# A change to a kernel

A Trainium2 kernel in raw Bass. Each change is traced through the code before it is run; then its result is given, and at the end why.

## The inputs

The reference program's inputs, by name, type and shape:

~~~text
x: float32 [2, 256, 256]
ctx_1024: float32 [2, 4096, 256]
mask_1x1xSxS2_bk1: bool [1, 1, 256, 4096]
L0_xattn_w_q: float32 [256, 256]
L0_xattn_b_q: float32 [256]
L0_xattn_w_k: float32 [256, 256]
L0_xattn_b_k: float32 [256]
L0_xattn_w_v: float32 [256, 256]
L0_xattn_b_v: float32 [256]
L0_xattn_w_o: float32 [256, 256]
L0_xattn_b_o: float32 [256]
L0_attn_Wq: float32 [256, 256]
L0_attn_Wk: float32 [256, 256]
L0_attn_Wv: float32 [512, 256]
L0_attn_Wg: float32 [512, 256]
L0_attn_Wo: float32 [256, 512]
L0_attn_gnorm_w: float32 [128]
L0_ffn_gate_w: float32 [256, 8]
L0_ffn_gate_b: float32 [8]
L0_ffn_expert_w: float32 [8, 256, 256]
L0_ffn_expert_b: float32 [8, 256]
~~~

## The kernel

This version passes the check below. Parts that the changes do not touch are left out, as marked.

~~~python
from contextlib import ExitStack, contextmanager
import numpy as np
import concourse.bass as bass
from concourse import mybir
F32 = mybir.dt.float32
BF16 = mybir.dt.bfloat16
I32 = mybir.dt.int32
F32R = mybir.dt.float32r
U8 = mybir.dt.uint8
U16 = mybir.dt.uint16
ALU = mybir.AluOpType
ACT = mybir.ActivationFunctionType
AXX = mybir.AxisListType.X
AXXY = mybir.AxisListType.XY
P = 128
NB = 2
NQ = 256
D = 256
# ... lines 19 to 21 left out
QT = NQ // P
TT = NB * QT
KIN = D // P
KB = 7
CH = KB * P
HC = CH // 2
G = 4
# ... lines 29 to 31 left out
PADV = 32
# ... lines 33 to 40 left out
MROW = NPROD * DK
COLS = 32
KROWS = MROW + 4
# ... lines 44 to 49 left out
NE = 8
# ... lines 51 to 85 left out
    GENERAL_RING += [("m", m) for m in TILES_AT[n_]]
A0, QB, S0, OB, XB = 0, 2, 4, 6, 7
XN_BANKS = (XB, S0)
XB_USES = [("rows", 0)]
for n_ in range(NU):
    XB_USES += [("out", OUT_AT[n_])] if n_ in OUT_AT else []
    XB_USES += [("rows", ROWS_AT[n_])] if n_ in ROWS_AT else []
XB_USES += [("out", STAGES - 1)]
XB_AT = {what: n for n, what in enumerate(XB_USES)}
# ... lines 95 to 104 stand in the diff
       "prob_ready": 2 * NU, "prob_used": NU, "outT_ready": STAGES, "out_turned": STAGES, "scaled": STAGES,
       "combined": STAGES, "hide_ready": 1, "pad_taken": 1, "masks_loaded": 32, "ctx_loaded0": 16, "ctx_loaded1": 16,
       "mrows_loaded0": 8 * STAGES, "mrows_loaded1": 8 * STAGES,
       "k_stacked0": 96, "k_stacked1": 96, "k_stacked2": 96, "k_stacked3": 96,
       "dve_chain": DVE_CHAIN}
LOOP_ONLY = ("diff_ready", "alpha_ready", "scaled", "hide_ready", "pad_taken", "masks_loaded")
TURNS = [("at", 0), ("at", 1), ("n2", 0), ("n2", 1), ("at", 2), ("at", 3), ("qk", 0), ("n2", 2), ("qk", 1),
         ("n2", 3), ("qk", 2), ("qk", 3), ("y", 0), ("y", 1), ("n3", 0), ("n3", 1),
         ("y", 2), ("y", 3), ("w", 0), ("n3", 2), ("n3", 3), ("w", 2)]
# ... lines 114 to 117 left out
TB, SIDE = 0, 2
AT_BANKS = (0, 1, 5, 6)
TWO_BANKS = 6
def turn_bank(kind, t):
    n = TURN_AT[kind, t]
    return OTHER_BANK.get((kind, t), TB) if n >= TWO_BANKS else n % 2
def side_bank(kind, t):
    return {("ro", 1): RET_BANKS[0], ("ro", 3): RET_BANKS[3]}.get((kind, t), SIDE)
PAIR_BANKS = (5, 6, 1, 7)
LONE = 4
RET_BANKS = (1, 7, 3, 4)
OTHER_BANK = {("y", 1): RET_BANKS[1], ("n3", 1): RET_BANKS[1], ("y", 3): RET_BANKS[2], ("n3", 3): RET_BANKS[2]}
def ret_place(t, h):
    first = (t % QT * 2 + h % 2) * RDV
    return RET_BANKS[t // QT * 2 + h // 2], slice(first, first + RDV)
class Chunk:
    def __init__(self, sems, it, loop):
        self.sems, self.it, self.loop = sems, it, loop
# ... lines 136 to 165 left out
def build(nc, a):
    with ExitStack() as ctx:
        place = {}
        def sb(name, shape, dt=F32):
            place[name] = nc.sbuf_base
            return ctx.enter_context(nc.sbuf_tensor(name, shape, dt))
# ... lines 172 to 178 left out
        x_in = sb("x_in", [P, TT, D])
        xbo = sb("xbo", [P, TT, D])
        xn = sb("xn", [P, TT, D])
        xnT = sb("xnT", [P, KIN, TT * P])
        wq = sb("wq", [P, KIN, D])
        wk = sb("wk", [P, KIN, D])
        wv = sb("wv", [P, KIN, D])
        wo = sb("wo", [P, KIN, D])
        bq = sb("bq", [P, KIN])
        bq4 = sb("bq4", [P, KIN])
        bk = sb("bk", [P, KIN])
        bv = sb("bv", [P, KIN])
        bo_row = sb("bo_row", [P, D])
        w_late = sb("w_late", [P, KIN * (2 * D + 2 * NV) + (NV // P) * D])
        gn = sb("gn", [P, 1])
        rope = sb("rope", [P, 2, QT, RDK // 2])
# ... lines 195 to 201 stand in the diff
        signs = sb("signs", [P, 2], BF16)
        minus = sb("minus", [P, 1])
        limit = sb("limit", [1, 1])
        early_sums = sb("early_sums", [P, 3])
        odd_row = sb("odd_row", [1, 512])
        any_odd = sb("any_odd", [1, 1])
        flags = sb("flags", [P, NBLK])
        wnd = sb("wnd", [1, 12, NCH])
        first_of = sb("first_of", [1, NCH])
# ... lines 211 to 218 left out
        x1 = mask_room[:, 0:TT * D].rearrange("p (t c) -> p t c", t=TT)
        x2 = mask_room[:, TT * D:2 * TT * D].rearrange("p (t c) -> p t c", t=TT)
# ... lines 221 to 239 left out
        mpart = sb("mpart", [P, 2, QT, 4, G], BF16)
        mrows = sb("mrows", [4 * G, 2, NQ], BF16)
        acc = sb("acc", [P, STAGES, TILES, E1])
        rsum = sb("rsum", [P, STAGES, TILES])
        stats = sb("stats", [P, TT, 6])
        moments = sb("moments", [P, TT, 2])
        glog = sb("glog", [P, TT, NE])
        gexp = sb("gexp", [P, TT, NE])
        nwts = sb("nwts", [P, TT, NE])
# ... lines 249 to 255 stand in the diff
        kpart_room = kpart[:, :, :, :].rearrange("p f c k -> p (f c k)")
        qparts = [room[:, 0:3 * TT * P // 2].bitcast(BF16).rearrange("p (c t) -> p c t", c=3)
                  for room in (xbo[:, :, :].rearrange("p t c -> p (t c)"), acc[:, :, :, :].rearrange("p s i e -> p (s i e)"))]
        q_rest = prob[:, :, :].rearrange("p a b -> p (a b)")[:, (PROBS - 2) * 2 * NQ:].rearrange("p (n q) -> p n q", n=NB * KIN)
        w_ret = w_late[:, 0:KIN * (2 * D + 2 * NV)].rearrange("p (c n) -> p c n", c=KIN)
        w_reto = w_late[:, KIN * (2 * D + 2 * NV):].rearrange("p (c n) -> p c n", c=NV // P)
        half = NKEY // 4
        sums = w_late[:, 0:half].bitcast(U16)
        sums2 = w_late[:, half:half + half // 2].bitcast(U16)
# ... lines 265 to 273 left out
        w_exp = [ctx_room[:, 0:NE * D].rearrange("p (e n) -> p e n", e=NE),
                 kpart_room[:, 0:2 * NE * D].bitcast(F32).rearrange("p (e n) -> p e n", e=NE)]
        ret_cols = KIN * (2 * D + 2 * NV)
        ret_high = sb_over("kstack", 0, "ret_high", [P, KIN, 2 * D + 2 * NV])
        ret_low = sb_over("w_late", 0, "ret_low", [P, KIN, 2 * D + 2 * NV])
        exp_high = sb_over("kstack", 4 * ret_cols, "exp_high", [P, KIN, NE, D])
        exp_low = [sb_over(of, 0, f"exp_low_{of}", [P, NE, D]) for of in ("ctxT", "kpart")]
        gate_parts = sb("gate_parts", [P, KIN, 2, NE], F32R)
# ... lines 282 to 296 left out
        at_tok = late2[:, 0:TT * D].rearrange("p (t c) -> p t c", t=TT)
        y_tok = late2[:, 1024:1024 + TT * NV].rearrange("p (t c) -> p t c", t=TT)
        bank = ctx.enter_context(nc.psum_tensor("bank", [P, 8, 512], F32))
        xbank_b = bank[:, XB, :].bitcast(BF16)
        names = """rows_of_one rows_begun rows_copied x_loaded x_second index_loaded wk_loaded wq_loaded wv_loaded w_loaded wo_loaded late_loaded const_ready ident_ready ones_ready
# ... lines 302 to 305 left out
            sq_ready y_ready var_ready root_ready side_ready side_taken neg_max exp_ready w_ready pair_ready pair_read
            dve_post out_written settled windows_added ret_loaded experts_loaded split high_taken""".split()
# ... lines 308 to 310 left out
        only = Chunk({n: sem(n) for n in [*(n for n in PER if n not in LOOP_ONLY), *("first_k_" + n for n in ("hi", "taken", "mid", "cut"))]}, 0, False)
# ... lines 312 to 326 left out
        def _(sp):
            def load_x(b, loaded):
                tiles = slice(QT * b, QT * b + QT)
# ... lines 330 to 334 left out
            load_ctx(0, slice(0, HC), s["ctx_half"])
            load_x(0, s["x_loaded"])
            load_ctx(0, slice(HC, CH), only["ctx_loaded0"])
# ... lines 338 to 347 left out
            def stack_edges(n, loaded):
                b, f = divmod(n, KIN)
                sp.dma_start(kstack[MROW:KROWS, b, f * HF:(f + 1) * HF, :], edge[:, :].unsqueeze(1).to_broadcast([KROWS - MROW, HF, CH])
# ... lines 351 to 360 left out
            def load_rows(c, st):
                b, g = divmod(st, NG)
                sp.wait_ge(*c.at("mrows_ready", st + 1))
                sp.dma_start(qstack[MROW:KROWS, G * g:G * g + G, b, :], mrows[:, st % 2, :]).then_inc(c[f"mrows_loaded{st % 2}"], 16)
            def late_weights():
                sp.dma_start(w_ret[:, :, :], a["w_ret"].rearrange("(c p) n -> p c n", p=P)).then_inc(s["ret_loaded"], 16)
                sp.dma_start(w_reto[:, :, :], a["w_reto"].rearrange("(c p) n -> p c n", p=P)).then_inc(s["late_loaded"], 16)
            def late_constants():
                sp.dma_start(bo_row[:, :], a["bo"].rearrange("(a n) -> a n", a=1).to_broadcast([P, D])).then_inc(s["w_loaded"], 16)
# ... lines 370 to 376 stand in the diff
                sp.dma_start(gb_row[:, :], a["gb"].rearrange("(a n) -> a n", a=1).to_broadcast([P, NE])).then_inc(s["late_loaded"], 16)
            def late_experts():
                sp.dma_start(w_exp[0], a["w_exp"][:, 0:P, :].rearrange("e p n -> p e n")).then_inc(s["experts_loaded"], 16)
                sp.dma_start(w_exp[1], a["w_exp"][:, P:2 * P, :].rearrange("e p n -> p e n")).then_inc(s["experts_loaded"], 16)
            def write_out():
                for t in range(TT):
                    sp.wait_ge(s["pair_read"], NE * (t + 1))
                    sp.wait_ge(s["side_taken"], SIDE_AT["bias", t // QT] + 1)
                    sp.dma_start(a["out"][t * P:(t + 1) * P, :], x_in[:, t, :]).then_inc(s["out_written"], 16)
# ... lines 386 to 398 left out
            load_ctx(1, slice(0, CH), only["ctx_loaded1"])
# ... lines 400 to 457 left out
        def _(pool):
# ... lines 459 to 468 left out
            pool.memset(edge[0:1, :], 0.0).then_inc(s["edge_ready"], 1)
            pool.wait_ge(s["edge_ready"], 2)
            pool.memset(kstack[MROW:KROWS, 0, 0:HF, :].rearrange("r h k -> r (h k)").bitcast(F32), TWO_ONES).then_inc(s["ones_ready"], 1)
            pool.wait_ge(s["ones_ready"], 1)
            def root(n, width, first=0):
                pool.wait_ge(s["var_ready"], n + 1)
                some = slice(first, first + width)
                pool.tensor_tensor(nw[:, 3, some], nw[:, 0, some], halves[:, 0:width], ALU.pow).then_inc(s["root_ready"], 1)
            def late_roots():
# ... lines 478 to 483 stand in the diff
            root(1, QT)
            pool.wait_ge(s["xn_ready"], TT)
            def scan():
                for t in range(QT):
                    pool.wait_ge(mask_loaded[t], 16)
                pool.tensor_copy(shown_late[:, :, :], mask_all[:, :, (FIRST + 1) * P:NKEY]).then_inc(s["odd_ready"], 1)
                pool.tensor_copy(hidden_early[:, :], mask_all[:, 1, EARLY // 2:EARLY]).then_inc(s["odd_ready"], 1)
            def keys_cut(c, n):
                f = n % KIN
# ... lines 493 to 504 left out
                pool.tensor_tensor(full, full, kpart[:, f, 0, :], ALU.subtract).then_inc(c["k_rest"], 1)
# ... lines 506 to 512 left out
                pool.tensor_tensor(kpart[:, f, 2, :], full, kpart[:, f, 1, :], ALU.subtract).then_inc(c["k_cut"], 1)
            def queries_cut(n):
# ... lines 515 to 519 left out
                pool.tensor_tensor(full, full, part[:, 0, :], ALU.subtract).then_inc(s["q_rest_mid"], 1)
# ... lines 521 to 523 left out
                pool.tensor_tensor(part[:, 2, :], full, part[:, 1, :], ALU.subtract).then_inc(s["q_cut"], 1)
# ... lines 525 to 536 left out
            def hide_all(c):
# ... lines 538 to 542 left out
                for kt in range(KB):
                    keys = slice(kt * P, (kt + 1) * P)
                    if kt < W0_OWN:
                        pool.tensor_scalar(hide_q[:, :, keys], mask_q[:, :, keys], HIDDEN, None, ALU.mult)
                        ins = pool.tensor_scalar(hide_k[:, kt, :], mask_k[:, kt, :], HIDDEN, None, ALU.mult)
                    else:
                        pool.tensor_scalar(hide_q[:, :, keys], mask_q[:, :, keys], pad[:, 0:1], HIDDEN, ALU.add, ALU.mult)
                        ins = pool.tensor_scalar(hide_k[:, kt, :], mask_k[:, kt, :], pad[:, 0:1], HIDDEN, ALU.add, ALU.mult)
# ... lines 551 to 559 left out
            def split_late(after):
                pool.wait_ge(s["ret_loaded"], 16)
                pool.tensor_copy(ret_high[:, :, :], w_ret[:, :, :]).then_inc(s["split"], 1)
                pool.wait_ge(s["split"], 1)
                def ret_rest(c):
                    pool.tensor_tensor(ret_low[:, c, :], w_ret[:, c, :], ret_high[:, c, :].bitcast(F32), ALU.subtract).then_inc(s["split"], 1)
                def exp_whole(c):
                    pool.tensor_copy(exp_high[:, c, :, :], w_exp[c]).then_inc(s["split"], 1)
                    pool.wait_ge(s["split"], SPLIT_EXPERT[c])
                def exp_rest(c, i):
                    some = slice(i * NE // 2, (i + 1) * NE // 2)
                    pool.tensor_tensor(exp_low[c][:, some, :], w_exp[c][:, some, :], exp_high[:, c, some, :].bitcast(F32), ALU.subtract
                                       ).then_inc(s["split"], 1)
# ... lines 573 to 575 left out
                pool.wait_ge(s["late_loaded"], 16 * LATE_LOADS)
                pool.tensor_copy(gate_parts[:, :, 0, :], w_gate[:, :, :]).then_inc(s["split"], 1)
                pool.wait_ge(s["split"], SPLIT_RET + 1)
                pool.tensor_tensor(gate_parts[:, :, 1, :], w_gate[:, :, :], gate_parts[:, :, 0, :].bitcast(F32), ALU.subtract).then_inc(s["split"], 1)
                pool.wait_ge(s["experts_loaded"], 32)
                exp_whole(0)
                exp_rest(0, 0)
                after(1)
                exp_rest(0, 1)
                exp_whole(1)
# ... lines 586 to 591 stand in the diff
                else:
                    pool.wait_ge(s["at_ready"], QT)
            with pool.If(fast > 0):
                pool.wait_ge(s["q_cut"], 3)
                pool.wait_ge(*only.at("max_cut", 2))
                keys_cut(only, 2)
                pool.wait_ge(*only.at("max_cut", 3))
                keys_cut(only, 3)
                pool.wait_ge(*only.at("max_cut", 4))
                stream_and_bias()
# ... lines 602 to 604 left out
            with pool.If(fast < 1):
# ... lines 606 to 613 left out
                with each_window(pool, count) as c:
# ... lines 615 to 617 left out
                    for st in range(STAGES):
                        pool.wait_ge(*c.at("alpha_ready", st + 1))
                        settle(pool)
                        pool.tensor_tensor(acc[:, st, :, :], acc[:, st, :, :],
                                           alpha[:, st % 4, :].unsqueeze(2).to_broadcast([P, TILES, E1]), ALU.mult).then_inc(c["scaled"], 1)
# ... lines 623 to 627 left out
        def _(pe):
# ... lines 629 to 633 left out
            def turn_first(b):
# ... lines 635 to 638 left out
                for t in range(QT):
                    pe.wait_ge(s["xn_ready"], QT * b + t + 1)
                    for f in range(KIN):
                        mm = pe.transpose(bank[:, XN_BANKS[b], f * NQ + t * P:f * NQ + (t + 1) * P], xn[:, QT * b + t, f * P:(f + 1) * P], ident[:, :])
                mm.then_inc(s["xnT_ready"], 1)
            def queries(n):
# ... lines 645 to 649 left out
                for i in range(KIN):
                    mm = pe.matmul(out, wq[:, i, f * P:(f + 1) * P], xnT[:, i, b * NQ:(b + 1) * NQ], start=(i == 0), stop=(i == KIN - 1),
                                   skip_group_check=True)
                mm.then_inc(s["q_ready"], 1)
# ... lines 654 to 666 left out
            def keys_half(c, n, h, rows=range(KIN)):
# ... lines 668 to 674 left out
                for i in rows:
                    mm = pe.matmul(bank[:, c.key_banks(n) + h, 0:HC], wk[:, i, f * P:(f + 1) * P], ctxT[:, b, i, h * HC:(h + 1) * HC],
                                   start=(i == 0), stop=(i == KIN - 1), skip_group_check=True)
                if KIN - 1 in rows:
                    mm.then_inc(c["k_ready"], 1)
# ... lines 680 to 684 left out
            def value_blocks(c, b, blocks, out):
                for k in blocks:
                    for i in range(KIN):
                        mm = pe.matmul(out[:, (k - blocks[0]) * D:(k - blocks[0] + 1) * D], ctxT[:, b, i, k * P:(k + 1) * P], wv[:, i, :],
                                       start=(i == 0), stop=(i == KIN - 1))
                mm.then_inc(c["v_ready"], 1)
# ... lines 691 to 699 left out
            def max_tile(c, m):
# ... lines 701 to 720 left out
                for half_ in range(2):
                    out = bank[:, pair + half_, 0:HC]
                    if not c.loop:
                        for j4 in range(0, P, COLS):
                            mm = pe.matmul(out[j4:j4 + COLS, :], qstack[0:MROW + 1, h, b, qt * P + j4:qt * P + j4 + COLS],
                                           kstack[0:MROW + 1, b, h, half_ * HC:(half_ + 1) * HC], start=True, stop=True,
                                           tile_position=(0, j4), skip_group_check=True)
                    else:
                        pe.matmul(out, qstack[0:MROW + 1, h, b, qt * P:(qt + 1) * P], kstack[0:MROW + 1, b, h, half_ * HC:(half_ + 1) * HC],
                                  start=True, stop=False, skip_group_check=True)
                        mm = pe.matmul(out, identb[:, :], hide_q[:, qt, half_ * HC:(half_ + 1) * HC], start=False, stop=True, skip_group_check=True)
                mm.then_inc(c["max_ready"], 1)
# ... lines 733 to 739 left out
            def turn_rows(c, st):
                pe.wait_ge(*c.at("max_cut", st + 1))
                take_last_bank(c, "rows", st)
                for qt in range(QT):
                    mm = pe.transpose(xbank_b[0:4 * G, qt * P:(qt + 1) * P],
                                      mpart[:, st % 2, qt, :, :].rearrange("p c h -> p (c h)"), identb[:, :])
                mm.then_inc(c["rows_turned"], 1)
            def first_rows():
# ... lines 748 to 751 left out
                for half_, where in enumerate((XB, OB)):
                    for hh in range(2):
                        for qt in range(QT):
                            mm = pe.matmul(bank[MROW:KROWS, where, hh * NQ + qt * P:hh * NQ + (qt + 1) * P],
                                           mpart[:, 0, qt, :, 2 * half_ + hh], identb[:, :], start=True, stop=True,
                                           tile_position=(0, MROW), skip_group_check=True)
                    mm.then_inc(only["rows_turned"] if half_ else s["rows_begun"], 1)
            def straight_rows(st):
                pe.wait_ge(*only.at("max_cut", st + 1))
                take_last_bank(only, "rows", st)
                for j in range(G):
                    for qt in range(QT):
                        mm = pe.transpose(xbank_b[MROW:KROWS, j * NQ + qt * P:j * NQ + (qt + 1) * P], mpart[:, st % 2, qt, :, j], identb[:, :],
                                          tile_position=(0, MROW))
                mm.then_inc(only["rows_turned"], 1)
            def turn_outputs(c, st):
                pe.wait_ge(*c.at("outT_ready", st + 1))
                take_last_bank(c, "out", st)
                for qt in range(QT):
                    mm = pe.transpose(bank[:, XB, qt * P:(qt + 1) * P], outT[:, st % 2, qt * P:(qt + 1) * P], ident[:, :])
                mm.then_inc(c["out_turned"], 1)
            def scores(c, u, jj):
# ... lines 774 to 787 left out
                for hh in range(2):
                    h = G * g + 2 * jj + hh
                    if not c.loop:
                        for j4 in range(0, P, COLS):
                            mm = pe.matmul(out[j4:j4 + COLS, hh * NQ:(hh + 1) * NQ], kstack[0:KROWS, b, h, kt * P + j4:kt * P + j4 + COLS],
                                           qstack[0:KROWS, h, b, :], start=True, stop=True, tile_position=(0, j4), skip_group_check=True)
                        continue
                    pe.matmul(out[:, hh * NQ:(hh + 1) * NQ], kstack[0:KROWS, b, h, kt * P:(kt + 1) * P], qstack[0:KROWS, h, b, :],
                              start=(hh == 0), stop=False, skip_group_check=True)
                if c.loop:
                    mm = pe.matmul(out, identb[:, :], hide_k[:, kt, :].unsqueeze(1).to_broadcast([P, 2, NQ]),
                                   start=False, stop=True, skip_group_check=True)
                mm.then_inc(c["score_ready"], 1)
            def weighted(c, u):
# ... lines 802 to 806 left out
                for j in range(G):
                    e = (G * g + j) * E1
                    mm = pe.matmul(bank[32 * j:32 * j + PADV, OB, 0:NQ], vals[:, b, kt, e:e + PADV],
                                   prob[:, (2 * u + j // 2) % PROBS, (j % 2) * NQ:(j % 2 + 1) * NQ], start=(kt == 0), stop=(kt == KB - 1),
                                   tile_position=(0, 32 * j), skip_group_check=True)
                mm.then_inc(c["prob_used"], 1)
# ... lines 813 to 847 left out
            def turn(kind, t, out, src, blocks, width=P):
                assert TURNS[len(turns)] == (kind, t)
                before = len(turns) - 1 if len(turns) < TWO_BANKS or (kind, t) in OTHER_BANK else len(turns)
                if before > 0:
                    pe.wait_ge(s["turn_taken"], before)
                for f in range(blocks):
                    mm = pe.transpose(out[:, f * P:(f + 1) * P], src[:, f * width:(f + 1) * width], ident[:, :])
                mm.then_inc(s["turned"], 1)
                turns.append((kind, t))
# ... lines 857 to 864 left out
            def attention_out(t):
                pe.wait_ge(s["wo_loaded"], 32)
                taken("at", t)
                for c in range(KIN):
                    mm = pe.matmul(bank[:, AT_BANKS[t], 0:D], xnT[:, c, t * P:(t + 1) * P], wo[:, c, :], start=(c == 0), stop=(c == KIN - 1))
                mm.then_inc(s["o_ready"], 1)
            def turn_at(t):
                pe.wait_ge(s["at_ready"], t + 1)
                turn("at", t, bank[:, turn_bank("at", t), :], at_tok[:, t, :], KIN)
            def turn_xn(kind, t):
                pe.wait_ge(s[kind + "_ready"], t + 1)
                turn(kind, t, bank[:, turn_bank(kind, t), :], xn[:, t, :], KIN)
            def project_ret(t, m, halves=(0, 1)):
# ... lines 878 to 880 left out
                cols = slice(m * 512, (m + 1) * 512)
# ... lines 882 to 885 left out
                for c in halves:
                    mm = pe.matmul(bank[:, 2 + m, :], xn_low[:, c, t * P:(t + 1) * P], ret_high[:, c, cols], start=False, stop=(c == KIN - 1))
                if KIN - 1 in halves:
                    mm.then_inc(s["proj_ready"], 1)
            def turn_first_half():
                pe.wait_ge(s["late_loaded"], 16 * LATE_LOADS)
                pe.wait_ge(s["split"], SPLIT_RET)
# ... lines 893 to 907 left out
            def tail_of_all(c):
                def turn_qk(t):
                    pe.wait_ge(s["rope_ready"], t + 1)
                    turn("qk", t, bank[:, TB, :], qk_rot[:, t % 2, :], 4)
# ... lines 912 to 948 left out
                def ret_values(r):
# ... lines 950 to 954 left out
                    cols = slice(h * RDV, (h + 1) * RDV)
# ... lines 956 to 958 left out
                    pe.matmul(early, w[:, 0:P], v_tok[:, 2 * b, cols], start=True, stop=True, skip_group_check=True)
                    pe.matmul(late_, w[:, P:2 * P], v_tok[:, 2 * b, cols], start=True, stop=False, skip_group_check=True)
                    pe.matmul(late_, w[:, 2 * P:3 * P], v_tok[:, 2 * b + 1, cols],
                              start=False, stop=True, skip_group_check=True).then_inc(s["ret_ready"], 1)
# ... lines 963 to 973 left out
                def retention_out(t):
# ... lines 975 to 977 left out
                    for c in range(4):
                        mm = pe.matmul(out[:, 0:D], yT[:, c, t * P:(t + 1) * P], w_reto[:, c, :], start=(c == 0), stop=(c == 3))
                    mm.then_inc(s["side_ready"], 1)
                def turn_y(t):
                    pe.wait_ge(s["y_ready"], RH * QT * (t // QT) + (RH if t % QT == 0 else RH * QT) + (RH // 2 if t % QT == 0 else 0))
                    turn("y", t, bank[:, turn_bank("y", t), :], y_tok[:, t, :], 4)
                def logits(t):
                    pe.wait_ge(s["split"], SPLIT_ALL)
                    taken("n3", t)
                    out = side("logit", t)
                    for c in range(KIN):
                        both = gate_parts[:, c, :, :].rearrange("p i e -> p (i e)")
                        for i, part in enumerate((xn_high, xn_low)):
                            mm = pe.matmul(out[:, 0:2 * NE], part[:, c, t * P:(t + 1) * P], both, start=(c == i == 0), stop=(c == i == KIN - 1))
                    mm.then_inc(s["side_ready"], 1)
                def split_product(out, t, c, experts):
                    high, low = xn_high[:, c, t * P:(t + 1) * P], xn_low[:, c, t * P:(t + 1) * P]
                    pe.matmul(out, high, exp_high[:, c, experts, :], start=(c == 0), stop=False, skip_group_check=True)
                    pe.matmul(out, high, exp_low[c][:, experts, :], start=False, stop=False, skip_group_check=True)
                    return pe.matmul(out, low, exp_high[:, c, experts, :], start=False, stop=(c == KIN - 1), skip_group_check=True)
                def pair(t, pr, halves=(0, 1)):
                    m = t * (NE // 2) + pr
                    if m >= len(PAIR_BANKS) and 0 in halves:
                        pe.wait_ge(s["pair_read"], 2 * (m - len(PAIR_BANKS) + 1))
                    for c in halves:
                        mm = split_product(bank[:, PAIR_BANKS[m % 4], :], t, c, slice(2 * pr, 2 * pr + 2))
                    if KIN - 1 in halves:
                        mm.then_inc(s["pair_ready"], 1)
                def last_four():
                    for i in range(LONE):
                        m = (TT * NE - LONE) // 2 + i
                        pe.wait_ge(s["pair_read"], 2 * (m - len(PAIR_BANKS) + 1))
                        for c in range(KIN):
                            mm = split_product(bank[:, PAIR_BANKS[m % 4], 0:D], TT - 1, c, slice(NE - LONE + i, NE - LONE + i + 1))
# ... lines 1012 to 1023 stand in the diff
                ret_scores(RH + 1)
                turn_y(1)
                retention_out(0)
                retention_out(1)
                ret_values(RH)
                ret_scores(RH + 2)
                ret_scores(RH + 3)
                ret_values(RH + 1)
                ret_values(RH + 2)
# ... lines 1033 to 1065 left out
            def odd_late():
# ... lines 1067 to 1069 left out
                for i in range(2 * LATE // ODD_LATE):
                    pe.matmul(bank[0:1, OB, 0:ODD_LATE], signs[:, 0:1], shown[:, i * ODD_LATE:(i + 1) * ODD_LATE],
                              start=(i == 0), stop=(i == 2 * LATE // ODD_LATE - 1), skip_group_check=True)
            def odd_early():
                pe.wait_ge(s["odd_ready"], 2)
                for i in range(EARLY // 2 // ODD_EARLY):
                    pe.matmul(bank[0:1, OB, ODD_LATE:ODD_ALL], signs[:, 1:2], hidden_early[:, i * ODD_EARLY:(i + 1) * ODD_EARLY],
                              start=(i == 0), stop=(i == EARLY // 2 // ODD_EARLY - 1), skip_group_check=True)
            def odd_sums():
                pe.wait_ge(s["early_summed"], 2)
                pe.wait_ge(s["uneven"], 1)
                pe.matmul(bank[0:1, OB, ODD_ALL:ODD_SUMS], minus[:, :], early_sums[:, :], start=True, stop=True,
                          skip_group_check=True).then_inc(s["odd_summed"], 1)
# ... lines 1083 to 1152 left out
        def _(act):
# ... lines 1154 to 1161 left out
            def first_row():
# ... lines 1163 to 1167 left out
                act.dma_start(kstack[MROW:MROW + 1, 0, 0:HF, :], edge[0:1, :].unsqueeze(1).to_broadcast([1, HF, CH])).then_inc(only["k_stacked0"], 16)
# ... lines 1169 to 1202 left out
            def values_out(c, n):
# ... lines 1204 to 1210 left out
                act.copy(vals[:, b, blocks[0]:blocks[0] + nk, 0:NH * E1].rearrange("p k (h e) -> p k h e", e=E1)[:, :, :, 0:DK],
                         src[:, 0:nk * D].rearrange("p (k h d) -> p k h d", k=nk, h=NH)).then_inc(c["v_evac"], 1)
# ... lines 1213 to 1266 left out
            def take_turn(kind, t, out, src, **how):
                assert TURNS[len(takes)] == (kind, t)
                act.wait_ge(s["turned"], len(takes) + 1)
                act.activation(out, src, ACT.Identity if "bias" in how else ACT.Copy, **how).then_inc(s["turn_taken"], 1)
                takes.append((kind, t))
            def take_xn(kind, t):
                assert TURNS[len(takes)] == (kind, t)
                act.wait_ge(s["turned"], len(takes) + 1)
                act.copy(xn_high[:, :, t * P:(t + 1) * P], bank[:, turn_bank(kind, t), 0:D].rearrange("p (f q) -> p f q", f=KIN)
                         ).then_inc(s["high_taken"], 1)
                takes.append((kind, t))
            def take_at(t):
                act.wait_ge(s["turned"], TURN_AT["at", t] + 1)
                act.activation(xnT[:, 0, t * P:(t + 1) * P], bank[:, turn_bank("at", t), 0:P], ACT.Identity, bias=bv[:, 0:1])
                take_turn("at", t, xnT[:, 1, t * P:(t + 1) * P], bank[:, turn_bank("at", t), P:2 * P], bias=bv[:, 1:2])
            def tail_of_all():
# ... lines 1283 to 1290 left out
                def take_qk(t):
                    take_turn("qk", t, qkT[:, :, t * P:(t + 1) * P], bank[:, TB, :].rearrange("p (f q) -> p f q", f=4))
# ... lines 1293 to 1295 left out
                        act.wait_ge(s["sq_ready"], QT * (2 * two + 2))
                    for t in range(QT * b, QT * b + QT):
                        for h in range(2 * two, 2 * two + 2):
                            where, cols = ret_place(t, h)
                            act.activation(squares[:, t % 2, h * RDV:(h + 1) * RDV], bank[:, where, cols],
                                           ACT.Square, accum_out=sumsq[:, t, h:h + 1]).then_inc(s["sq_ready"], 1)
                def take_y(t):
                    take_turn("y", t, yT[:, :, t * P:(t + 1) * P], bank[:, turn_bank("y", t), :].rearrange("p (f q) -> p f q", f=4), scale=gn[:, 0:1])
                def gate_exp(t):
                    act.wait_ge(s["neg_max"], t // QT + 1)
# ... lines 1306 to 1312 stand in the diff
                    if t:
                        take_qk(t - 1)
                    take_v(t)
                    if t:
                        take_xn("n2", t + 1)
                    gate(t)
                take_qk(TT - 2)
                squares_of(0, 0)
                squares_of(0, 1)
                take_v(TT - 1)
                take_qk(TT - 1)
                gate(TT - 1)
                act.wait_ge(s["late_loaded"], 16 * LATE_LOADS)
# ... lines 1326 to 1398 left out
        def _(dve):
# ... lines 1400 to 1407 left out
            def post(ins, wait=True):
                then("dve_post", ins, wait)
# ... lines 1410 to 1415 left out
            def normalize(which, src, tiles, done, between=(), scale=1.0):
# ... lines 1417 to 1419 left out
                dve.tensor_scalar(nw[:, 0, 0:m], moments[:, t0:t0 + m, 1], scale ** -2, EPS * scale ** -2, ALU.mult, ALU.add).then_inc(s["var_ready"], 1)
                rsqrt(between)
                for t in tiles:
                    dve.tensor_scalar(xn[:, t, :], src[:, t, :], moments[:, t, 0:1], nw[:, 3, t - t0:t - t0 + 1],
                                      ALU.subtract, ALU.mult).then_inc(s[done], 1)
# ... lines 1425 to 1438 left out
            def first_rest(h):
                part = slice(h * HC, (h + 1) * HC)
# ... lines 1441 to 1445 left out
                return dve.scalar_tensor_tensor(rest[:, part], bank[:, only.key_banks(0) + h, 0:HC], bk[:, 0:1], kpart[:, 0, 0, part], ALU.add, ALU.subtract)
# ... lines 1447 to 1451 left out
            dve.tensor_tensor(kpart[:, 0, 2, :], rest, kpart[:, 0, 1, :], ALU.subtract).then_inc(only["first_k_cut"], 1)
            part = qparts[0][:, :, 0:NQ]
            dve.wait_ge(s["q0_hi"], 1)
            dve.scalar_tensor_tensor(q_rest[:, 0, :], bank[:, QB, 0:NQ], bq4[:, 0:1], part[:, 0, :], ALU.add, ALU.subtract).then_inc(s["q0_taken"], 1)
# ... lines 1456 to 1458 left out
            dve.tensor_tensor(part[:, 2, :], q_rest[:, 0, :], part[:, 1, :], ALU.subtract).then_inc(s["q0_cut"], 1)
            first_layernorm(1)
            dve.wait_ge(s["first_row"], 2)
            dve.scalar_tensor_tensor(early_sums[:, 2:3], hidden_from[:, :], float(NQ), hidden_from[:, :], ALU.subtract, ALU.mult).then_inc(s["uneven"], 1)
# ... lines 1463 to 1479 left out
            def list_windows():
# ... lines 1481 to 1488 left out
                pre(dve.tensor_scalar(code[:, 0, :], index[:, :], float(KB), float(W0_OWN + 1 - KB), ALU.mult, ALU.add))
# ... lines 1490 to 1495 left out
                pre(dve.tensor_tensor(wnd[:, 1, :], wnd[:, 7, :], starts, ALU.mult))
                pre(dve.tensor_reduce(first_of[:, 0:1], wnd[:, 1, :], AXX, ALU.max))
                pre(dve.tensor_reduce(wnd[:, 11, 0:1], wnd[:, 7, :], AXX, ALU.add))
                pre(dve.tensor_scalar(wnd[:, 11, 1:2], wnd[:, 11, 0:1], 1.0, 0.0, ALU.subtract, ALU.max))
                dve.tensor_scalar(n_windows[:, :], wnd[:, 11, 0:1], 1.0, None, ALU.max).then_inc(s["more_ready"], 1)
                dve.scalar_tensor_tensor(pad_row[:, :], index[:, :], wnd[:, 11, 1:2], wnd[:, 7, 0:1].to_broadcast([1, NCH]),
                                         ALU.is_equal, ALU.mult).then_inc(s["sums_ready"], 1)
                for r in range(1, NCH):
                    pre(dve.scalar_tensor_tensor(wnd[:, 1 + r, :], wnd[:, r, :], first_of[:, r - 1:r], wnd[:, r, :], ALU.is_lt, ALU.mult))
                    pre(dve.tensor_reduce(first_of[:, r:r + 1], wnd[:, 1 + r, :], AXX, ALU.max))
                dve.wait_ge(s["more_ready"], 1)
                dve.tensor_scalar(chunk_list[:, :], first_of[:, :], 1.0, 0.0, ALU.subtract, ALU.max).then_inc(s["more_ready"], 1)
# ... lines 1508 to 1525 left out
            def new_maximum(c, st):
                mp = mpart[:, st % 2, :, :, :]
                if c.loop:
# ... lines 1529 to 1532 left out
                    dve.tensor_tensor(mdiff[:, st % 2, :], mnew[:, :], mrun[:, st, :], ALU.subtract).then_inc(c["diff_ready"], 1)
# ... lines 1534 to 1539 left out
                link(c, dve.tensor_tensor(mrest[:, :, :], mv, mp[:, :, 1, :], ALU.subtract), wait=False)
                link(c, dve.tensor_tensor(mp[:, :, 2, :], mv, mp[:, :, 1, :], ALU.subtract))
                dve.tensor_tensor(mp[:, :, 3, :], mrest[:, :, :], mp[:, :, 2, :], ALU.subtract).then_inc(c["max_cut"], 1)
# ... lines 1543 to 1578 left out
            def tokens_of(b, members):
                groups, first = slice(members[0], members[-1] + 1), members[0] - b * NG
                post(dve.reciprocal(rsum[:, groups, :], acc[:, groups, :, DK]))
                for qt in range(QT):
                    av = acc[:, groups, qt * G:(qt + 1) * G, 0:DK]
                    rv = rsum[:, groups, qt * G:(qt + 1) * G].unsqueeze(3).to_broadcast([P, len(members), G, DK])
                    out = at_tok[:, b * QT + qt, :].rearrange("p (g h d) -> p g h d", g=NG, h=G)[:, first:first + len(members)]
                    ins = dve.tensor_tensor(out, av, rv, ALU.mult)
# ... lines 1587 to 1597 left out
            def take_stream():
                for t in range(QT):
                    dve.wait_ge(s["turned"], TURN_AT["n2", t] + 1)
                    dve.tensor_copy(xn_high[:, :, t * P:(t + 1) * P], bank[:, turn_bank("n2", t), 0:D].rearrange("p (f q) -> p f q", f=KIN)
                                    ).then_inc(s["high_taken"], 1)
                    take_low("n2", t)
            def take_low(kind, t):
                n = t + 1 + (TT if kind == "n3" else 0)
                dve.wait_ge(s["high_taken"], n)
                dve.tensor_tensor(xn_low[:, :, t * P:(t + 1) * P], bank[:, turn_bank(kind, t), 0:D].rearrange("p (f q) -> p f q", f=KIN),
                                  xn_high[:, :, t * P:(t + 1) * P].bitcast(F32), ALU.subtract).then_inc(s["turn_taken"], 1)
            def first_stream(b):
                dve.wait_ge(s["xbo_ready"], TT)
                for t in range(QT * b, QT * b + QT):
                    dve.wait_ge(s["o_ready"], t + 1)
                    dve.tensor_tensor(x1[:, t, :], bank[:, AT_BANKS[t], 0:D], xbo[:, t, :], ALU.add).then_inc(s["x1_taken"], 1)
                dve.wait_ge(s["x1_taken"], QT * (b + 1))
            def tail_of_all(begun):
                tokens_of(1, range(2 * NG - 1 if begun else NG, 2 * NG))
                dve.wait_ge(s["late_loaded"], 16 * LATE_LOADS)
                HP = 2 * RH
                def rope_products(t):
                    dve.wait_ge(s["proj_ready"], 3 * t + 1)
                    qk = bank[:, 2, :].rearrange("p (h e) -> p h e", e=RDK // 2)
                    co, si = (rope[:, i, t % 2, :].unsqueeze(1).to_broadcast([P, 2 * HP, RDK // 2]) for i in (0, 1))
                    xc, xs = (ropes[:, i, :].rearrange("p (h e) -> p h e", e=RDK // 2) for i in (0, 1))
                    post(dve.tensor_tensor(xc, qk, co, ALU.mult))
                    dve.tensor_tensor(xs, qk, si, ALU.mult).then_inc(s["rope_read"], 1)
# ... lines 1626 to 1629 left out
                def rope_first(t):
                    if t >= 2:
                        dve.wait_ge(s["turned"], TURN_AT["qk", t - 2] + 1)
                    post(dve.tensor_tensor(rotated(t)[:, :, 0, :], c4[:, :, 0, :], s4[:, :, 1, :], ALU.subtract), False)
                def rope_second(t):
                    dve.tensor_tensor(rotated(t)[:, :, 1, :], c4[:, :, 1, :], s4[:, :, 0, :], ALU.add).then_inc(s["rope_ready"], 1)
                def gate_product(t):
                    dve.wait_ge(s["tanh_ready"], t + 1)
                    dve.scalar_tensor_tensor(gated[:, t, :], tanh_g[:, t % 2, :], 1.0, bank[:, 4, :], ALU.add, ALU.mult).then_inc(s["gated_ready"], 1)
# ... lines 1639 to 1649 left out
                def decay_weights(r):
# ... lines 1651 to 1653 left out
                    dve.tensor_tensor(attn[:, r % 2, :], bank[:, 5 + r % 2, 0:3 * P], decay[:, r % RH, :], ALU.mult).then_inc(s["att_done"], 1)
                four = QT * RH // 2
                def variances(b):
                    for two in range(2):
                        dve.wait_ge(s["sq_ready"], QT * RH * b + four * (two + 1))
                        sums = sumsq[:, QT * b:QT * (b + 1), 2 * two:2 * two + 2]
                        dve.tensor_scalar(nw[:, 0, four * two:four * (two + 1)].rearrange("p (t h) -> p t h", t=QT), sums,
                                          4.0 / RDV, 4.0 * EPS, ALU.mult, ALU.add).then_inc(s["var_ready"], 1)
                def norm_and_gate(b):
                    tiles = range(QT * b, QT * b + QT)
                    dve.wait_ge(s["gated_ready"], tiles[-1] + 1)
                    for two in range(2):
                        rsqrt()
                        for t in tiles:
                            for h in range(2 * two, 2 * two + 2):
                                where, src = ret_place(t, h)
                                cols = slice(h * RDV, (h + 1) * RDV)
                                i = four * two + t % QT * 2 + h % 2
                                dve.scalar_tensor_tensor(y_tok[:, t, cols], bank[:, where, src], nw[:, 3, i:i + 1],
                                                         gated[:, t, cols], ALU.mult, ALU.mult).then_inc(s["y_ready"], 1)
                def second_stream(b, between=(), amid=lambda: None):
                    tiles = range(QT * b, QT * b + QT)
                    for t in tiles:
# ... lines 1677 to 1680 left out
                        dve.tensor_tensor(x2[:, t, :], bank[:, side_bank("ro", t), 0:D], x1[:, t, :], ALU.add).then_inc(s["side_taken"], 1)
# ... lines 1682 to 1684 left out
                def gate_logits(b):
                    tiles = range(QT * b, QT * b + QT)
                    both = slice(QT * b, QT * b + QT)
                    for t in tiles:
                        n_ = SIDE_AT["logit", t] + 1
                        dve.wait_ge(s["side_ready"], n_)
                        post(dve.tensor_tensor(glog[:, t, :], bank[:, SIDE, 0:NE], gb_row[:, :], ALU.add))
                        dve.tensor_tensor(glog[:, t, :], bank[:, SIDE, NE:2 * NE], glog[:, t, :], ALU.add).then_inc(s["side_taken"], 1)
                    dve.wait_ge(s["side_taken"], n_)
                    dve.tensor_reduce(gmax[:, both], glog[:, both, :], AXX, ALU.max, negate=True).then_inc(s["neg_max"], 1)
                def gate_weights(b):
                    both = slice(QT * b, QT * b + QT)
                    def wide(i):
                        return gw1[:, i, :].unsqueeze(2).to_broadcast([P, QT, NE])
                    dve.wait_ge(s["exp_ready"], QT * (b + 1))
                    post(dve.reciprocal(gw1[:, 0, :], gsum[:, both]))
                    post(dve.tensor_tensor(glog[:, both, :], gexp[:, both, :], wide(0), ALU.mult))
                    post(dve.scalar_tensor_tensor(gexp[:, both, :], glog[:, both, :], 0.1, glog[:, both, :], ALU.is_ge, ALU.mult))
# ... lines 1703 to 1710 stand in the diff
                        lone = t * NE + e >= TT * NE - LONE
                        if lone:
                            m = (TT * NE - LONE) // 2 + t * NE + e - (TT * NE - LONE)
                        dve.wait_ge(s["pair_ready"], m + 1)
                        half_ = 0 if lone else e % 2
                        src = bank[:, PAIR_BANKS[m % 4], half_ * D:(half_ + 1) * D]
                        dve.scalar_tensor_tensor(x_in[:, t, :], src, nwts[:, t, e:e + 1], x_in[:, t, :] if e else x2[:, t, :], ALU.mult, ALU.add).then_inc(s["pair_read"], 1)
                        dve.wait_ge(s["pair_read"], t * NE + e + 1)
                def add_biases(b):
                    n_ = SIDE_AT["bias", b] + 1
                    both = x_in[:, QT * b:QT * (b + 1), :].rearrange("p t c -> p (t c)")
                    dve.wait_ge(s["side_ready"], n_)
                    dve.tensor_tensor(both, both, bank[:, SIDE, :], ALU.add).then_inc(s["side_taken"], 1)
# ... lines 1724 to 1733 left out
                dve.wait_ge(s["rope_ready"], TT)
                gate_product(TT - 1)
                decay_weights(RH)
                decay_weights(RH + 1)
                second_stream(0, [lambda: decay_weights(RH + 2)])
                decay_weights(RH + 3)
                take_low("n3", 0)
                take_low("n3", 1)
                variances(1)
# ... lines 1743 to 1748 stand in the diff
                add_experts(1, range(2, 4))
                take_low("n3", 2)
                add_experts(1, range(4, 5))
                take_low("n3", 3)
                add_experts(1, range(5, 7))
# ... lines 1754 to 1760 stand in the diff
            for m in range(FIRST_TILES):
                take_maximum(only, m)
            fast = is_fast(dve)
            with dve.If(fast > 0):
                steps(only)
                tail_of_all(True)
            count["dve_post"] = 0
            count["roots"] = NB
            with dve.If(fast < 1):
# ... lines 1770 to 1801 left out
def kernel(**inputs):
# ... lines 1803 to 1806 left out
    arrays = {
        "x": g["x"].reshape(NB * NQ, D),
# ... lines 1809 to 1816 left out
        "w_exp": g["L0_ffn_expert_w"], "b_exp": g["L0_ffn_expert_b"],
# ... lines 1818 to 1825 left out
    args["out"] = nc.dram_tensor("out_x", (NB * NQ, D), F32, kind="ExternalOutput").ap()
    build(nc, args)
    r = run(nc, [{f"in_{k}": v for k, v in arrays.items()}], core_ids=[0])
    return r.results[0]["out_x"].reshape(NB, NQ, D)
~~~

## The check

Each version is built for the chip and then run in the instruction-level simulator with its race detector on. The run must end, and the outputs must be finite and agree with the reference within bounds. A version can fail by a data race, a semaphore race, a deadlock, NaN or inf, wrong values, a read of memory that it has not written, or a refusal by the build. The simulator fills memory that was never written with NaN and refuses most reads of bytes that still belong to an earlier tile.

## Change 1, to the kernel above

~~~diff
--- before.py
+++ after.py
@@ -95,10 +95,11 @@
 LAST_STEPS = NU - 10
 assert LAST_STEPS > max(TILE_STEP)
 DVE_CHAIN = 5 * STAGES
-LATE_LOADS = 7
+LATE_LOADS = 9
+BROWS, BLOW = 40, 32
 SPLIT_RET = 3
 SPLIT_EXPERT = (6, 9)
-SPLIT_ALL = 11
+SPLIT_ALL = 14
 PER = {"k_ready": 8, "k_hi": 4, "k_rest": 4, "k_taken": 4, "k_mid": 4, "k_cut": 4, "v_ready": NVP + 2, "v_evac": NVP + 2,
        "max_ready": NT, "max_read": NT, "diff_ready": STAGES,
        "max_cut": STAGES, "alpha_ready": STAGES, "rows_turned": STAGES, "mrows_ready": STAGES, "score_ready": 2 * NU,
@@ -195,7 +196,7 @@
         decay = sb("decay", [P, RH, 3 * P])
         w_gate = sb("w_gate", [P, KIN, NE])
         gb_row = sb("gb_row", [P, NE])
-        b_exp = sb("b_exp", [NE, D])
+        b_exp = sb("b_exp", [BROWS, D])
         index = sb("index", [1, NCH])
         code = sb("code", [1, 2, NCH])
         blocks = sb("blocks", [P, NBLK])
@@ -249,7 +250,9 @@
         gmax = sb("gmax", [P, TT])
         gsum = sb("gsum", [P, TT])
         gw1 = sb("gw1", [P, 4, QT])
-        wT = sb("wT", [NE, TT, P])
+        wT = sb("wT", [BROWS, TT, P], F32R)
+        b_parts = sb("b_parts", [BROWS, D], F32R)
+        w_parts = sb("w_parts", [P, TT, BROWS], F32R)
         nw = sb("nw", [P, 4, QT * RH])
         halves = sb("halves", [P, QT * RH])
         sumsq = sb("sumsq", [P, TT, RH])
@@ -370,7 +373,8 @@
                 sp.dma_start(wo[:, :, :], a["wo"].rearrange("(c p) n -> p c n", p=P)).then_inc(s["wo_loaded"], 16)
                 sp.dma_start(bv[:, :], a["bv"]).then_inc(s["wo_loaded"], 16)
                 sp.dma_start(w_gate[:, :, :], a["w_gate"].rearrange("(c p) n -> p c n", p=P)).then_inc(s["late_loaded"], 16)
-                sp.dma_start(b_exp[:, :], a["b_exp"]).then_inc(s["late_loaded"], 16)
+                for row in (0, NE, BLOW):
+                    sp.dma_start(b_exp[row:row + NE, :], a["b_exp"]).then_inc(s["late_loaded"], 16)
                 sp.dma_start(rope[:, :, :, :], a["rope"]).then_inc(s["late_loaded"], 16)
                 sp.dma_start(decay[:, :, :], a["decay"]).then_inc(s["late_loaded"], 16)
                 sp.dma_start(gn[:, :], a["gn"].rearrange("(p a) -> p a", a=1)).then_inc(s["late_loaded"], 16)
@@ -478,6 +482,8 @@
                 four = QT * RH // 2
                 for n, (width, first) in enumerate(((QT, 0), (QT, 0), (four, 0), (four, four), (QT, 0), (four, 0), (four, four), (QT, 0))):
                     root(NB + n, width, first)
+            pool.memset(b_parts[:, :].bitcast(F32), 0.0)
+            pool.memset(w_parts[:, :, :].bitcast(F32), 0.0)
             pool.memset(halves[:, :], -0.5).then_inc(s["root_ready"], 1)
             pool.wait_ge(s["root_ready"], 1)
             root(0, QT)
@@ -586,6 +592,11 @@
                 exp_rest(1, 0)
                 after(2)
                 exp_rest(1, 1)
+                pool.tensor_copy(b_parts[0:2 * NE, :], b_exp[0:2 * NE, :]).then_inc(s["split"], 1)
+                pool.wait_ge(s["split"], SPLIT_ALL - 2)
+                pool.tensor_copy(b_parts[BLOW:BROWS, :], b_exp[BLOW:BROWS, :]).then_inc(s["split"], 1)
+                pool.wait_ge(s["split"], SPLIT_ALL - 1)
+                pool.tensor_tensor(b_parts[BLOW:BROWS, :], b_exp[BLOW:BROWS, :], b_parts[BLOW:BROWS, :].bitcast(F32), ALU.subtract).then_inc(s["split"], 1)
             def between_cuts(i):
                 if i < 2:
                     pool.wait_ge(*only.at("max_cut", 6 + i))
@@ -1012,12 +1023,12 @@
                         mm.then_inc(s["pair_ready"], 1)
                 def turn_weights(t):
                     pe.wait_ge(s["w_ready"], t // QT + 1)
-                    turn("w", t, bank[0:NE, TB, :], nwts[:, t:t + QT, :].rearrange("p t e -> p (t e)"), QT, NE)
+                    turn("w", t, bank[0:BROWS, TB, :], w_parts[:, t:t + QT, :].bitcast(F32).rearrange("p t e -> p (t e)"), QT, BROWS)
                 def biases(b):
                     taken("w", QT * b)
                     out = side("bias", b)
                     for i in range(QT):
-                        mm = pe.matmul(out[:, i * D:(i + 1) * D], wT[:, QT * b + i, :], b_exp[:, :], start=True, stop=True, skip_group_check=True)
+                        mm = pe.matmul(out[:, i * D:(i + 1) * D], wT[:, QT * b + i, :], b_parts[:, :], start=True, stop=True, skip_group_check=True)
                     mm.then_inc(s["side_ready"], 1)
                 turn_y(0)
                 ret_scores(RH)
@@ -1306,7 +1317,7 @@
                     act.activation(gexp[:, t, :], glog[:, t, :], ACT.Exp, bias=gmax[:, t:t + 1], accum_out=gsum[:, t:t + 1]).then_inc(s["exp_ready"], 1)
                 def take_weights(t):
                     n = QT
-                    take_turn("w", t, wT[:, t:t + n, :], bank[0:NE, TB, 0:n * P].rearrange("e (t q) -> e t q", t=n))
+                    take_turn("w", t, wT[:, t:t + n, :], bank[0:BROWS, TB, 0:n * P].rearrange("e (t q) -> e t q", t=n))
                 take_at(2)
                 take_at(3)
                 for t in range(TT - 1):
@@ -1703,8 +1714,14 @@
                     post(dve.tensor_reduce(gw1[:, 1, :], gexp[:, both, :], AXX, ALU.add))
                     post(dve.scalar_tensor_tensor(gw1[:, 2, :], gw1[:, 1, :], 0.0, gw1[:, 1, :], ALU.is_equal, ALU.add))
                     post(dve.reciprocal(gw1[:, 3, :], gw1[:, 2, :]))
-                    dve.tensor_tensor(nwts[:, both, :], gexp[:, both, :], wide(3), ALU.mult).then_inc(s["w_ready"], 1)
-                    dve.wait_ge(s["w_ready"], b + 1)
+                    post(dve.tensor_tensor(nwts[:, both, :], gexp[:, both, :], wide(3), ALU.mult))
+                def weight_parts(b):
+                    both = slice(QT * b, QT * b + QT)
+                    high = w_parts[:, both, :].rearrange("p t (i e) -> p t i e", e=NE)[:, :, 0::BLOW // NE, :]
+                    some = nwts[:, both, :].unsqueeze(2).to_broadcast([P, QT, 2, NE])
+                    post(dve.tensor_copy(high, some))
+                    dve.tensor_tensor(w_parts[:, both, NE:2 * NE], nwts[:, both, :], w_parts[:, both, 0:NE].bitcast(F32), ALU.subtract
+                                      ).then_inc(s["w_ready"], 1)
                 def add_experts(t, experts):
                     for e in experts:
                         m = t * (NE // 2) + e // 2
@@ -1743,6 +1760,7 @@
                 gate_logits(0)
                 norm_and_gate(1)
                 gate_weights(0)
+                weight_parts(0)
                 add_experts(0, range(0, 6))
                 second_stream(1, [lambda e=e: add_experts(1, [e]) for e in (0, 1)], lambda: add_experts(0, range(6, NE)))
                 add_biases(0)
@@ -1754,7 +1772,9 @@
                 gate_logits(1)
                 add_experts(1, range(7, NE))
                 gate_weights(1)
-                add_experts(2, range(NE))
+                add_experts(2, range(0, 2))
+                weight_parts(1)
+                add_experts(2, range(2, NE))
                 add_experts(3, range(0, 1))
                 add_biases(1)
                 add_experts(3, range(1, NE))
~~~

### Trace

1. The diff, hunk by hunk.
- Constants: `LATE_LOADS` 7 to 9, `BROWS, BLOW = 40, 32`, `SPLIT_ALL` 11 to 14.
- `b_exp` grows from [8, 256] to [40, 256], fp32.
- `wT` becomes [40, 4, 128] F32R; new `b_parts` [40, 256] and `w_parts` [128, 4, 40], both F32R.
- SP: three DMAs into `b_exp` rows 0:8, 8:16, 32:40, each adding 16 to `late_loaded`.
- Pool: two memsets through `.bitcast(F32)` on `b_parts` and `w_parts`, no increment, ahead of the `halves` memset.
- Pool, end of `split_late`: two copies and a subtract into `b_parts`, three increments of `split`.
- PE: `turn_weights` transposes `w_parts` into `bank[0:40, TB]`; `biases` reads `b_parts`.
- ACT: `take_weights` copies 40 partitions into `wT`.
- DVE: `gate_weights` ends in `post`; new `weight_parts` writes `w_parts` and increments `w_ready`.
- DVE order: `weight_parts(0)` follows `gate_weights(0)`; `weight_parts(1)` follows `add_experts(2, range(0, 2))`.

2. `late_loaded`. Printed loads before: `w_reto`, `w_gate`, `b_exp`, `rope`, `decay`, `gn`, `gb_row`, which is 7. One load becomes three, so 9, and every printed wait is `16 * LATE_LOADS` = 144, the full count. Pool's `pool.wait_ge(s["late_loaded"], 16 * LATE_LOADS)` precedes its reads of `b_exp`. Those reads cover rows 0:16 and 32:40, all loaded; rows 16:32 are never read.

3. `split` counts. `ret_high` gives 1, two `ret_rest` give 3 = `SPLIT_RET`. The gate copy gives 4, the gate subtract 5, `exp_whole(0)` 6, two rests 8, `exp_whole(1)` 9, two rests 11. This matches `SPLIT_EXPERT = (6, 9)` and the old 11. The new instructions give 12, 13, 14, and the waits `SPLIT_ALL - 2` = 12 and `SPLIT_ALL - 1` = 13 sit after the first and second copy. Can 12 be met by different increments? Increments 10, 11 and 12 are in flight together on one engine, but 12 is reached only when all twelve issued so far have landed. The subtract reads and rewrites rows 32:40 after the wait for 13.

4. Memsets against later Pool writes. The Trainium skill, GPSIMD Engine Reference, warns that consecutive Pool instructions are no barrier between cores. The memsets carry no increment; the next instruction, `pool.memset(halves[:, :], -0.5).then_inc(s["root_ready"], 1)`, is followed by `pool.wait_ge(s["root_ready"], 1)`. Each core keeps its own partitions and works through instructions in turn, so the `halves` completion implies that each core has passed its share of both memsets. The copies into `b_parts` come after that wait.

5. Memset of `w_parts` against the DVE write. `weight_parts(0)` follows `norm_and_gate(1)`, which calls `rsqrt()`. The body of `rsqrt` is left out. Pool's `root` increments `root_ready` only after the wait of step 4, and `gate_logits(0)` waits on `side_ready`, raised by `logits` after `split` reaches 14. That second chain orders the memset before the DVE write.

6. Does PE read `b_parts` too early? `biases` has no wait on `split`, but `logits` holds `pe.wait_ge(s["split"], SPLIT_ALL)`, now 14. `biases(b)` needs turn ("w", 2b), which needs `w_ready`, which follows `gate_logits(b)` and so `logits`. Could the higher wait deadlock? The three new Pool instructions wait only on their own increments. Lines that call `late_roots` are left out; by the printed lines only three short compute instructions are added at the end of `split_late`.

7. `weight_parts` indices. `w_parts[:, both, :]` is [128, 2, 40]; with e = 8 it is [128, 2, 5, 8]; `0::BLOW // NE` is `0::4`, blocks 0 and 4, columns 0:8 and 32:40. `some` is [128, 2, 2, 8], the same shape. The subtract writes columns 8:16 from `nwts` and columns 0:8, after the waiting `post`. Columns 16:32 keep the memset's zeros. The removed `dve.wait_ge(s["w_ready"], b + 1)` guarded DVE's own reads of `nwts`; `post(...)` with `wait=True` now does so. `w_ready` still counts 1 for b = 0 and 2 for b = 1, met by `t // QT + 1` for t = 0 and 2. DVE never rereads columns 8:16.

8. Does delaying `weight_parts(1)` close a cycle? Before it, DVE waits on `pair_ready` ≥ 9 (t = 2, e = 0 and 1, m = 8). If PE issued `turn_weights(2)` before `pair(2, 0)`, PE would wait on `w_ready` ≥ 2 while DVE waits on pair 8. The PE order of the tail, lines 1033 to 1065, is left out, so this stays open on the printed text.

9. Transpose and copy. The source for t = 0 is [128, 80]; f = 0 takes columns 0:40, f = 1 columns 40:80, writing `bank[0:40, 0, 0:128]` and `128:256`. ACT reads exactly `bank[0:40, TB, 0:256]` after `turned`, and writes `wT[:, 0:2, :]`; t = 2 writes `wT[:, 2:4, :]`. The bank waits in `turn` are unchanged.

10. Values. Rows of `wT`: 0:8 w_high, 8:16 w_low, 16:32 zero, 32:40 w_high. Rows of `b_parts`: 0:16 b_high twice, 16:32 zero, 32:40 b_low. The product is w_high·b_high + w_low·b_high + w_high·b_low; only low·low is dropped, a negligible term. Space added per partition is 1024 + 640 bytes; `wT` and `b_exp` keep their row sizes. The total cannot be formed.

11. Operand legality, partitions. Pool accesses start at partitions 0 and 32, which is why `BLOW` is 32; both inputs of the subtract start at 32. The matmul has K = 40 from partition 0, M = 128, N = 256 at columns 0 and 256 of one bank, both operands F32R. Each matmul is its own group with `start=True, stop=True`, so the second clearing bits costs no data.

12. Operand legality, writers of F32R bytes. Who writes each byte the F32R matmul reads? `wT`: ACT, under F32R. `b_parts` rows 0:16 and 32:40: Pool under F32R. Rows 16:32: only `pool.memset(b_parts[:, :].bitcast(F32), 0.0)`, a write typed fp32 that the matmul then consumes as float32r. Every printed F32R operand of the passing kernel (`gate_parts`, for one) is written under F32R and bitcast only on reads, so this pattern is new. The Trainium skill, DMA: Bandwidth & Descriptors, treats a float32r destination as a cast, which shows that a float32r write is a conversion and not a plain fp32 store. Whether the build refuses an fp32-typed producer of a float32r matmul operand, the Trainium skill does not say. Zero is exact in either format, so the values are unaffected. `w_parts` is read by the transpose as F32, so its memset matches its reader.

13. Weighing. Counts, orders, indices and values close on printed lines, and no race or unwritten read shows. Two places stay open. The PE order of step 8 would give a deadlock only in one arrangement of unseen lines. Step 12 is certain in its facts on every schedule: `biases` feeds a float32r matmul with rows whose sole printed writer is typed fp32, against the discipline of every other such operand. A type check would meet that at build time, before any run. The forecast is a refusal by the build, with a pass as the close alternative.

Verdict before the run: the build refuses it (chance of passing: 42 in 100).

### Result

The version failed with a data race.

~~~text
RaceCondition: Serialization hazard (Pool instruction with Q7 core 0 reading SBUF partitions 32-47 then Pool instruction with Q7 core 2 reading SBUF partitions 32-47): the earlier instruction is Pool instruction #65 and engine Pool is only synchronized with Pool instructions through #64 when the current instruction issues; two Q7 cores both reading, or both writing, the same 16 SBUF partitions at the same time can corrupt data and hang the Pool engine (seen on trn2 hardware). Make the Pool engine wait for the earlier instruction's completion before it issues the current one.
Earlier instruction:
I-525 :  PL TensorTensor wait:S[split]>=13 out=[dt.float32r@b_parts_set+8192:[[256, 8], [1, 256]]] in=[dt.float32@b_exp_set+8192:[[256, 8], [1, 256]], dt.float32@b_parts_set+8192:[[256, 8], [1, 256]]] op=AluOpType.subtract  update:S[split]++1
Current instruction:
I-527 :  PL TensorTensor wait:S[var_ready]>=3 out=[dt.float32@nw_set+24:[[32, 128], [1, 2]]] in=[dt.float32@nw_set:[[32, 128], [1, 2]], dt.float32@halves_set:[[8, 128], [1, 2]]] op=AluOpType.pow  update:S[root_ready]++1
~~~

## Trying a fix

The message names a read hazard on partitions 32-47. Instruction #65 (I-525) is the new subtract on `b_parts[BLOW:BROWS, :]`. Its operands start at partition 32 = `BLOW`, and Q7 cores are counted from the start partition, so core 0 reads that block. I-527, the `ALU.pow` of `root`, starts at partition 0, so core 2 reads it. I-527 waits only for `var_ready` >= 3; the last wait on `split`, for 13, covers Pool through #64. The subtract's own increment, number 14, has no Pool wait. Pool must wait for `split` >= `SPLIT_ALL` = 14. Placed directly behind the subtract in `split_late`, the wait covers whatever follows on either path. The two new copies already have waits for 12 and 13 behind them, and moving `BLOW` would not be a smaller cure.

~~~diff
--- before.py
+++ after.py
@@ -598,4 +598,5 @@
                 pool.wait_ge(s["split"], SPLIT_ALL - 1)
                 pool.tensor_tensor(b_parts[BLOW:BROWS, :], b_exp[BLOW:BROWS, :], b_parts[BLOW:BROWS, :].bitcast(F32), ALU.subtract).then_inc(s["split"], 1)
+                pool.wait_ge(s["split"], SPLIT_ALL)
             def between_cuts(i):
                 if i < 2:
~~~

The wait for 14 is met only when all fourteen increments of `split` have landed, the subtract's included, so the next Pool instruction cannot overlap its reads at partition 32. No count or space changes, and Pool waits only on its own finished work, so the wait closes no cycle. What remains is a fault that the race hid, such as the unseen PE order around `turn_weights(2)` or the float32r bias product. Both seem less likely than a pass. Chance of passing: 83 in 100.

The patched version passed the check.

The run confirms that one Pool wait removes the reported hazard and that neither the unseen PE order nor the float32r product fails in the check; the patched version was not run on a chip. The patch cures the fault by a true order. It gives up the overlap of the subtract with the next Pool instruction and no part of the change. A wait in `root` would have to spare its early calls.

## Why change 1 failed

The rule comes from the message: two Q7 cores must not both read, or both write, the same 16 partitions at once, even in different tensors. In the passing kernel `root` had no such wait either, but its likely neighbour `exp_rest(1, 1)` spans all partitions from 0, so each core stayed on its own. On trn2 such a meeting has been seen to corrupt data and hang the engine; whether it occurs depends on timing.

The trace in hindsight. No step checked the Pool instruction after the final subtract for overlap. Step 3 ended at "The subtract reads and rewrites rows 32:40 after the wait for 13". Step 6 named `late_roots` but tested only for deadlock. Step 4's "Each core keeps its own partitions" holds for the memsets it judged, which all start at partition 0; the message shows that it does not carry over to a pair of instructions of which one starts at partition 32. Step 11 treated that start as a legality question only.

The printed code showed the gap: both copies are followed by a Pool wait on `split`, the subtract by none, the only printed wait for the full `SPLIT_ALL` is PE's, and `root` spans 128 partitions.

Step 13's "no race or unwritten read shows" is false. Step 12's refusal did not occur: the patched version keeps `pool.memset(b_parts[:, :].bitcast(F32), 0.0)` and builds. It also keeps the DVE order of step 8 without deadlock. The counts of steps 2, 3, 7 and 10 hold.

To carry over. When a change adds a Pool compute instruction, compare the start partitions of its operands with those of the Pool instructions before and after it. Where different starts let two different cores both read, or both write, the same 16 partitions, even in different tensors, Pool must wait for the earlier instruction's completion before it issues the later one. Check the last instruction of the added block against what follows it too.
